# A change to a kernel

A Trainium2 kernel in raw Bass. Each change is traced through the code before it is run; then its result is given, and at the end why.

## The inputs

From the reference program:

~~~python
kernel_name = 'mk_prb_d1_jaxref_r8_dfd5ea'
_drawn_inputs = setup_inputs
def setup_inputs(seed: int=0):
    np.random.seed(seed)
    _w = jnp.asarray
    def _L0_attn_setup():
        import jax, jax.numpy as jnp
        import numpy as np
        NUM_HEADS = 16
        D_KV = 64
        NUM_BUCKETS = 32
        MAX_DISTANCE = 128
        def _relative_position_bucket(rel_pos, num_buckets=NUM_BUCKETS, max_distance=MAX_DISTANCE):
            nb = num_buckets // 2
            buckets = (rel_pos > 0).astype(jnp.int32) * nb
            rel = jnp.abs(rel_pos)
            max_exact = nb // 2
            is_small = rel < max_exact
            rel_if_large = max_exact + (jnp.log(jnp.maximum(rel, 1).astype(jnp.float32) / max_exact) / np.log(max_distance / max_exact) * (nb - max_exact)).astype(jnp.int32)
            rel_if_large = jnp.minimum(rel_if_large, nb - 1)
            return buckets + jnp.where(is_small, rel, rel_if_large)
        key = jax.random.key(seed)
        ks = jax.random.split(key, 6)
        B, S, D = (2, 256, 128)
        s = 1.0 / np.sqrt(D)
        return {'hidden_states': jax.random.normal(ks[0], (B, S, D), jnp.float32), 'Wq': jax.random.normal(ks[1], (D, NUM_HEADS * D_KV), jnp.float32) * s, 'Wk': jax.random.normal(ks[2], (D, NUM_HEADS * D_KV), jnp.float32) * s, 'Wv': jax.random.normal(ks[3], (D, NUM_HEADS * D_KV), jnp.float32) * s, 'Wo': jax.random.normal(ks[4], (NUM_HEADS * D_KV, D), jnp.float32) * s, 'rel_emb': jax.random.normal(ks[5], (NUM_BUCKETS, NUM_HEADS), jnp.float32)}
    _L0_attn_in = _L0_attn_setup()
    def _L0_ffn_setup():
        import jax, jax.numpy as jnp
        import numpy as np
        B, S, D, E, F = (2, 256, 128, 14, 256)
        key = jax.random.key(seed)
        k = jax.random.split(key, 4)
        h = jax.random.normal(k[0], (B, S, D), dtype=jnp.float32)
        router_w = jax.random.normal(k[1], (D, E), dtype=jnp.float32) * 0.02
        w1 = jax.random.uniform(k[2], (E, D, F), dtype=jnp.float32, minval=-1.0, maxval=1.0) * float(np.sqrt(6.0 / D))
        w2 = jax.random.uniform(k[3], (E, F, D), dtype=jnp.float32, minval=-1.0, maxval=1.0) * float(np.sqrt(6.0 / F))
        b1 = jnp.zeros((E, F), dtype=jnp.float32)
        b2 = jnp.zeros((E, D), dtype=jnp.float32)
        return {'h': h, 'router_w': router_w, 'w1': w1, 'b1': b1, 'w2': w2, 'b2': b2}
    _L0_ffn_in = _L0_ffn_setup()
    _d = {'L0_attn_hidden_states': _L0_attn_in['hidden_states'], 'L0_attn_Wq': _L0_attn_in['Wq'], 'L0_attn_Wk': _L0_attn_in['Wk'], 'L0_attn_Wv': _L0_attn_in['Wv'], 'L0_attn_Wo': _L0_attn_in['Wo'], 'L0_attn_rel_emb': _L0_attn_in['rel_emb'], 'L0_ffn_router_w': _L0_ffn_in['router_w'], 'L0_ffn_w1': _L0_ffn_in['w1'], 'L0_ffn_b1': _L0_ffn_in['b1'], 'L0_ffn_w2': _L0_ffn_in['w2'], 'L0_ffn_b2': _L0_ffn_in['b2']}
    _x0 = _d['L0_attn_hidden_states']
    _d['L0_attn_hidden_states'] = jax.random.normal(jax.random.fold_in(jax.random.key(seed), 1), (1, 2048, 128), dtype=_x0.dtype)
    del _x0
    return _d
def setup_inputs(seed=0):
    import zlib
    import numpy as np
    out = dict(_drawn_inputs(seed))
    spreads = {'L0_ffn_b1': (0.0, 0.8), 'L0_ffn_b2': (0.0, 0.8)}
    factors = {}
    for name, (base, spread) in spreads.items():
        noise = np.random.default_rng([zlib.crc32(name.encode()), seed]).standard_normal(out[name].shape)
        drawn = base * np.exp(spread * noise) if base else spread * noise
        out[name] = jnp.asarray(drawn.astype(out[name].dtype))
    for name, factor in factors.items():
        out[name] = (out[name] * factor).astype(out[name].dtype)
    return out
~~~

## The kernel

This version passes the check below. Parts that the changes do not touch are left out, as marked.

~~~python
from contextlib import ExitStack
import concourse.bass as bass
from concourse import mybir
F32 = mybir.dt.float32
F32R = mybir.dt.float32r
ALU = mybir.AluOpType
ACT = mybir.ActivationFunctionType
AX = mybir.AxisListType
P = 128
S = 2048
D = 128
H = 16
DH = 64
NB = 32
E = 14
F = 256
FH = F // P
T = S // P
QB = 512
CH = S // QB
TC = QB // P
PAIRS = H // 2
STEPS = T // 2
SLOT = CH * STEPS
RING = 4
FAR = 91
EPS = 1e-5
CREDIT = 2
LOW = -3.0e38
WE = 1280
WN = 512
TE = 1152
TN = 384
GW = WE + 2 * WN
PADS = 8
MT = (S + E * (P - 1)) // P
XG = -(-MT // TC)
IDENT, TRI, RANK, THR, TILES = GW, GW + P, GW + 2 * P, GW + 2 * P + E, GW + 2 * P + E + T
CW = TILES + MT
QK, VAL, MAX, MROW, OUT, SORTED = range(6)
DA = DH + 1
DO = D + 1
# ... lines 43 to 49 left out
        for place in range(3):
# ... lines 51 to 60 left out
FIRST_TASKS = slot_tasks(True)
TURN_TASKS = slot_tasks(False)
def final_tasks():
    steps = [[[t for t in place if t[0] == OUT] for place in step] for step in slot_tasks(False)]
    for m in range(XG):
        steps[10 + 2 * m][1].append((SORTED, m))
    return steps
def flat(steps):
    return [task for step in steps for place in step for task in place]
FINAL_TASKS = final_tasks()
PREP = len(flat(FIRST_TASKS))
TASKS = len(flat(TURN_TASKS))
OUTS = 2 * CH
QKS = max(n for n, t in enumerate(flat(TURN_TASKS)) if t[0] == QK) + 1
FIRST_QKS = max(n for n, t in enumerate(flat(FIRST_TASKS)) if t[0] == QK) + 1
def near_windows(c, j):
    found = []
    for z in range(2):
        kt = 2 * j + z
        if -1 <= kt - TC * c <= TC:
            right = kt - TC * c >= 2
            lo, hi = (-FAR + 1, 2 * P) if right else (-P, P + FAR - 1)
            off = P * kt - QB * c
            a, b = max(0, lo + off), min(QB, hi + off)
            found.append((z, a, b, int(right), a - off + P))
    return found
NEAR_STEPS = [(c, j) for c in range(CH) for j in range(STEPS) if near_windows(c, j)]
NEARS = len(NEAR_STEPS)
def right_based(c, j):
    return 2 * j - TC * c >= 2
def build(nc, x, wq, wk, wv, wo, rel_emb, router_w, w1, b1, w2, b2, consts, out):
    ctx = ExitStack()
    with ctx:
        def sb(name, shape, dt=F32):
            return ctx.enter_context(nc.sbuf_tensor(name, shape, dt))
        def sem(name):
            return ctx.enter_context(nc.semaphore(name))
        g_dram = nc.dram_tensor("bias_by_distance", (H, GW), F32, kind="Internal").ap()
        emax_dram = nc.dram_tensor("max_tables", (H, P, TE), F32, kind="Internal").ap()
        enear_dram = nc.dram_tensor("near_tables", (2, H, P, TN), F32, kind="Internal").ap()
        xs_dram = nc.dram_tensor("sorted_tokens", (MT * P, D), F32, kind="Internal").ap()
        ys_dram = nc.dram_tensor("sorted_outputs", (MT * P, D), F32, kind="Internal").ap()
        ident = sb("ident", [P, P])
        masks = sb("masks", [NB, GW])
        relb = sb("relb", [NB, H])
        wv_sb = sb("wv_sb", [P, H * DH])
        wide = sb("wide", [P, max(S + GW, MT * P)])
        g_sb = wide[0:H, S:S + GW]
        y = sb("y", [P, T, D])
        xn = sb("xn", [P, T, D])
        xnT = wide[:, 0:S]
        stats = sb("stats", [P, T, 6])
        mv = sb("mv", [P, T, 2])
        rstd = sb("rstd", [P, T])
        epst = sb("epst", [P, 1])
        unread = sb("unread", [P, 4])
# ... lines 117 to 119 left out
        k_hh = [sb(f"k_hh{p}", [P, S], F32R) for p in range(2)]
        k_l1 = [sb(f"k_l1{p}", [P, S], F32R) for p in range(2)]
        v_sb = [sb(f"v_sb{p}", [P, T, DA]) for p in range(2)]
        e_max = [sb(f"e_max{p}", [P, TE]) for p in range(2)]
        e_near = [sb(f"e_near{p}", [P, 2, TN]) for p in range(2)]
        mx = sb("mx", [P, T, CH])
        mcol = sb("mcol", [P, T])
        wait_carrier = sb("wait_carrier", [P, T * CH])
        mrow = sb("mrow", [T, P], F32R)
        probs = [sb(f"probs{r}", [P, 2, QB]) for r in range(RING)]
        rden = sb("rden", [P, 2])
        o_sb = sb("o_sb", [DA, S])
        wo_sb = sb("wo_sb", [DA, H + 1, DO])
        rw = sb("rw", [P, E])
        ones = sb("ones", [P, P])
        tri = sb("tri", [P, P])
        rank = sb("rank", [P, E])
        thr = sb("thr", [P, T])
        tnum = sb("tnum", [P, MT])
        lmax = sb("lmax", [P, T])
        less = sb("less", [P, T, E])
        expd = sb("expd", [P, T, E])
        total = sb("total", [P, T])
        gate = sb("gate", [P, T])
        top = sb("top", [P, T, E])
        ranked = sb("ranked", [P, T, E])
        best = sb("best", [P, T])
        hot = sb("hot", [P, T, E])
        seen = [sb(f"seen{p}", [P, PADS + T, E]) for p in range(2)]
        over = sb("over", [P, E, T])
        ntiles = [sb(f"ntiles{p}", [P, PADS + E]) for p in range(2)]
        base = sb("base", [P, E])
        place = sb("place", [P, T, E])
        place2 = sb("place2", [P, T, E])
        slotf = sb("slotf", [P, T])
        slot_u = sb("slot_u", [P, T], mybir.dt.uint32)
        before_j = sb("before_j", [P, MT, E])
        owner = sb("owner", [P, MT])
        owner2 = sb("owner2", [P, MT])
        owner_i = sb("owner_i", [P, MT], mybir.dt.int32)
        zeros = sb("zeros", [P, D])
        xs = sb("xs", [P, MT, D])
        xsT = wide[:, 0:MT * P]
        w1_sb = [sb(f"w1_sb{u}", [P, F]) for u in range(4)]
        w2_sb = [sb(f"w2_sb{u}", [P, FH, D]) for u in range(4)]
        b1_sb = sb("b1_sb", [P, E, FH])
        b2_sb = masks[0:1, 0:E * D].rearrange("p (e d) -> p e d", d=D)
        hid = [sb(f"hid{p}", [P, FH, P]) for p in range(2)]
        sc = [ctx.enter_context(nc.psum_tensor(f"sc{p}", [P, 2, QB], F32)) for p in range(2)]
        ob = [ctx.enter_context(nc.psum_tensor(f"ob{p}", [P, QB], F32)) for p in range(2)]
        mb = [ctx.enter_context(nc.psum_tensor(f"mb{p}", [P, QB], F32)) for p in range(2)]
# ... lines 171 to 174 left out
        biases_in = sem("biases_in")
        fixed_set = sem("fixed_set")
# ... lines 177 to 189 left out
        scores_ready = sem("scores_ready")
        near_added = sem("near_added")
        exp_done = sem("exp_done")
        probs_used = sem("probs_used")
        o_stored = sem("o_stored")
        rden_done = sem("rden_done")
        task_ready = sem("task_ready")
        task_done = sem("task_done")
        hi_done = sem("hi_done")
# ... lines 199 to 206 left out
        owners_done = sem("owners_done")
# ... lines 208 to 219 left out
        def task_bank(hh, k):
            return mb[(PREP + TASKS * hh + k) % 2]
        def tasks_before(g):
            return PREP + TASKS * g
        block = ctx.enter_context(nc.Block())
        @block.sync
        def _(sp):
            def load_w(par, h):
                sp.dma_start(wqk[:, par, 0:DH], wq[:, bass.ds(h * DH, DH)]).then_inc(w_in[par], 16)
                sp.dma_start(wqk[:, par, DH:2 * DH], wk[:, bass.ds(h * DH, DH)]).then_inc(w_in[par], 16)
            def skewed(first, n, base, width):
                return bass.AP(tensor=g_dram.tensor, offset=first * GW + base + P, ap=[[GW, n], [-1, P], [1, width]])
            def load_emax(par, h):
                sp.dma_start(e_max[par][:, :], emax_dram[bass.ds(h, 1)].rearrange("a p c -> (a p) c")).then_inc(emax_in[par], 16)
            def load_enear(par, h):
                for v in range(2):
                    sp.dma_start(e_near[par][:, v, :],
                                 enear_dram[v, bass.ds(h, 1)].rearrange("a p c -> (a p) c")).then_inc(enear_in[par], 16)
# ... lines 238 to 249 left out
            sp.dma_start(b1_sb[:, :, :], b1.rearrange("e (f p) -> p e f", p=P),
                         allow_slow_non_contiguous=True).then_inc(biases_in, 16)
            sp.wait_ge(fixed_set, FIXED)
            sp.dma_start(wo_sb[0:DH, 1:H + 1, 0:D], wo.rearrange("(h k) d -> k h d", k=DH)).then_inc(wo_in, 16)
            sp.dma_start(xs_dram.rearrange("(j p) d -> p j d", p=P),
                         zeros[:, :].unsqueeze(1).to_broadcast([P, MT, D])).then_inc(zeros_out, 16)
            sp.wait_ge(g_copied, 5)
            sp.dma_start(b2_sb[:, :, :], b2.unsqueeze(0)).then_inc(biases_in, 16)
            sp.dma_start(g_dram, g_sb[:, :]).then_inc(g_out, 16)
            sp.wait_ge(g_out, 16)
            for lo, n in ((0, 2), (2, H - 2)):
                sp.dma_start(emax_dram[lo:lo + n], skewed(lo, n, 0, TE)).then_inc(tables_out, 16)
                for v in range(2):
                    sp.dma_start(enear_dram[v, lo:lo + n], skewed(lo, n, WE + v * WN, TN)).then_inc(tables_out, 16)
# ... lines 264 to 269 left out
            def row_of_maxima(par, n):
                sp.wait_ge(task_done, n)
                sp.dma_start(q_m[par][DH:DH + 1, :].bitcast(F32), mrow[:, :].bitcast(F32)).then_inc(mrow_in, 16)
            row_of_maxima(0, PREP)
            def pair(i, last):
                for hh in range(2):
                    g = 2 * i + hh
                    sp.wait_ge(task_done, tasks_before(g))
                    if not last:
                        load_w(hh, g + 2)
                        load_emax(hh, g + 2)
                    if not (last and hh):
                        sp.wait_ge(probs_used, RING + SLOT * g)
                        load_enear(1 - hh, g + 1)
                        if last:
                            sp.wait_ge(scattered, 16 * T)
                            sp.dma_start(xs[:, :, :], xs_dram.rearrange("(j p) d -> p j d", p=P)).then_inc(xs_in, 16)
                        row_of_maxima(1 - hh, tasks_before(g) + flat(TURN_TASKS).index((MROW, 0)) + 1)
            with sp.Fori(0, PAIRS - 1) as i:
                pair(i, False)
# ... lines 290 to 295 left out
            def store_tiles(n, count):
                sp.wait_ge(e_copied, CREDIT + n + count)
                sp.dma_start(ys_dram[bass.ds(n * P, count * P), :].rearrange("(j p) d -> p j d", p=P),
                             xs[:, bass.ds(n, count), :]).then_inc(ys_out, 16)
# ... lines 300 to 328 left out
        def _(pe):
# ... lines 330 to 364 left out
            def scores(par, c, j, z, step):
                kt = 2 * j + z
                pe.matmul(sc[step % 2][:, z, :], k_hh[par][:, kt * P:(kt + 1) * P],
                          q_hl[par][:, c * QB:(c + 1) * QB], start=True, stop=False)
                mm = pe.matmul(sc[step % 2][:, z, :], k_l1[par][0:DA, kt * P:(kt + 1) * P],
                               q_m[par][0:DA, c * QB:(c + 1) * QB], start=False, stop=True)
                if z:
                    mm.then_inc(scores_ready, 1)
            pe.wait_ge(hot_done, 1)
            pe.wait_ge(fixed_set, FIXED)
            hotv = hot[:, :, :].rearrange("p t e -> p (t e)")
            pe.matmul(ob[1][:, 0:T * E], tri[:, :], hotv, start=True, stop=True)
            pe.matmul(ob[1][:, T * E:2 * T * E], ones[:, :], hotv, start=True, stop=True).then_inc(prefix_ready, 1)
            pe.transpose(ob[0][:, 0:P], ident[:, :], ident[:, :]).then_inc(probs_used, RING)
            pe.wait_ge(g_copied, 5)
            for k, (kind, n) in enumerate(flat(FIRST_TASKS)):
                if k >= 2:
                    pe.wait_ge(task_done, k - 1)
                prepare(0, kind, n, mb[k % 2], wv_sb[:, 0:DH], 32, FIRST_QKS, 1).then_inc(task_ready, 1)
            pe.wait_ge(mrow_in, 16)
            for z in range(2):
                scores(0, 0, 0, z, 0)
            pe.wait_ge(wo_in, 16)
            pe.wait_ge(slots_done, 1)
            def project(m, w, bank):
                for t in range(2):
                    q = (2 * m + t) * P
                    mm = pe.matmul(bank[:, t * DO:(t + 1) * DO], o_sb[:, q:q + P], w, start=True, stop=True)
                return mm
            def pair(i, last):
                for hh in range(2):
                    g = 2 * i + hh
                    final = last and hh == 1
                    done = [0]
                    def tasks(s, place):
                        for kind, m in (FINAL_TASKS if final else TURN_TASKS)[s][place]:
                            k = done[0]
                            bank = task_bank(hh, k)
                            pe.wait_ge(task_done, tasks_before(g) + k - 1)
                            if kind == OUT:
                                pe.wait_ge(o_stored, CREDIT + CH * g + (m // 2 + 1) % CH)
                                head = g if m // 2 == CH - 1 else g + 1
                                w = wo_sb[:, bass.ds(head, 1), :].rearrange("p a d -> p (a d)")
                                mm = project(m, w, bank)
                            elif kind == SORTED:
                                if m == 0:
                                    pe.wait_ge(xs_in, 16)
                                for t in range(TC * m, min(TC * (m + 1), MT)):
                                    mm = pe.transpose(bank[:, (t % TC) * P:(t % TC + 1) * P], xs[:, t, :], ident[:, :])
                            else:
                                wv_of_head = wv_sb[:, bass.ds((g + 1) * DH, DH)]
                                mm = prepare(1 - hh, kind, m, bank, wv_of_head, 32 * (i + 1 + hh),
                                             tasks_before(g) + QKS, g + 2)
                            mm.then_inc(task_ready, 1)
                            done[0] += 1
                    for s in range(SLOT):
                        c, j = s // STEPS, s % STEPS
                        n = SLOT * g + s
                        for z in range(2):
                            if not (final and s == SLOT - 1):
                                if z == 0:
                                    pe.wait_ge(exp_done, CREDIT - 1 + n)
                                if s == SLOT - 1:
                                    if z == 0:
                                        pe.wait_ge(mrow_in, 16 * (g + 2))
                                    scores(1 - hh, 0, 0, z, s + 1)
                                else:
                                    scores(hh, (s + 1) // STEPS, (s + 1) % STEPS, z, s + 1)
                            tasks(s, z)
                        pe.wait_ge(exp_done, CREDIT + n + 1)
                        if j == 0:
                            pe.wait_ge(o_stored, CREDIT - 1 + CH * g + c)
                        for z in range(2):
                            kt = 2 * j + z
                            mm = pe.matmul(ob[c % 2][0:DA, :], v_sb[hh][:, kt, :], probs[s % RING][:, z, :],
                                           start=(kt == 0), stop=(kt == T - 1))
                            if z:
                                mm.then_inc(probs_used, 1)
                            tasks(s, 2 + z)
            with pe.Fori(0, PAIRS - 1) as i:
                pair(i, False)
            pair(PAIRS - 1, True)
            pe.wait_ge(o_stored, CREDIT + CH * H)
            for half in range(2):
                pe.wait_ge(task_done, LAST_TASK + half - 1)
                project(2 * (CH - 1) + half, wo_sb[:, H, :], mb[(LAST_TASK + half) % 2]).then_inc(task_ready, 1)
            pe.wait_ge(task_done, LAST_TASK + 2)
            def hidden(u, n, count):
                pe.wait_ge(tile_in[u], count)
                for f in range(FH):
                    mm = pe.matmul(sc[u % 2][:, 0, f * P:(f + 1) * P], w1_sb[u][:, f * P:(f + 1) * P],
                                   xsT[:, bass.ds(n * P, P)], start=True, stop=True)
                mm.then_inc(h_ready, 1)
            def outputs(u, n):
                e = pe.value_load(owner_i[0:1, bass.ds(n, 1)], min_val=0, max_val=E - 1)
# ... lines 460 to 476 left out
        def _(act):
# ... lines 478 to 480 left out
            for c in range(CH):
                act.wait_ge(xt_ready, c + 1)
                act.activation(xnT[:, c * QB:(c + 1) * QB], sc[c // 2][:, c % 2, :], ACT.Copy).then_inc(xt_copied, 1)
            act.wait_ge(route, 2)
            act.activation(expd[:, :, :], less[:, :, :], ACT.Exp).then_inc(route_exp, 1)
            def parts(par, n, bank):
                cols = slice(n * QB, (n + 1) * QB)
                act.activation(q_m[par][0:DH, cols], bank[0:DH, :], ACT.Copy)
                act.activation(k_hh[par][DH:P, cols], bank[DH:P, :], ACT.Copy)
                act.activation(k_hh[par][0:DH, cols], bank[DH:P, :], ACT.Copy).then_inc(hi_done, 1)
            def exponentials(par, c, j, n, s, near_count):
                if near_windows(c, j):
                    act.wait_ge(near_added, near_count)
                else:
                    act.wait_ge(scores_ready, n + 1)
                act.wait_ge(probs_used, n + 1)
                bias = e_near[par][:, 0, 0:1] if right_based(c, j) else 0.0
                act.activation(probs[s % RING][:, :, :], sc[s % 2][:, :, :], ACT.Exp, bias=bias).then_inc(exp_done, 1)
            for k, (kind, m) in enumerate(flat(FIRST_TASKS)):
                if kind == QK:
                    act.wait_ge(task_ready, k + 1)
                    parts(0, m, mb[k % 2])
            act.activation(unread[:, 0:1], epst[:, 0:1], ACT.Exp).then_inc(exp_done, CREDIT)
            act.activation(unread[:, 2:3], epst[:, 0:1], ACT.Exp).then_inc(o_stored, CREDIT)
            exponentials(0, 0, 0, 0, 0, 1)
            def pair(i, last):
                for hh in range(2):
                    g = 2 * i + hh
                    final = last and hh == 1
                    done = [0]
                    def tasks(s, place):
                        for kind, m in (FINAL_TASKS if final else TURN_TASKS)[s][place]:
                            if kind == QK:
                                act.wait_ge(task_ready, tasks_before(g) + done[0] + 1)
                                parts(1 - hh, m, task_bank(hh, done[0]))
                            done[0] += 1
                    for s in range(SLOT):
                        tasks(s, 0)
                        if not (final and s == SLOT - 1):
                            if s == SLOT - 1:
                                c, j, par, head = 0, 0, 1 - hh, g + 1
                            else:
                                c, j, par, head = (s + 1) // STEPS, (s + 1) % STEPS, hh, g
                            count = sum(1 for q in NEAR_STEPS if q <= (c, j))
                            exponentials(par, c, j, SLOT * g + s + 1, s + 1, NEARS * head + count)
                        for place in range(1, 4):
                            tasks(s, place)
                        if s % STEPS == STEPS - 1:
                            c = s // STEPS
                            act.wait_ge(probs_used, RING + SLOT * g + s + 1)
                            act.activation(o_sb[:, c * QB:(c + 1) * QB], ob[c % 2][0:DA, :], ACT.Copy).then_inc(o_stored, 1)
            with act.Fori(0, PAIRS - 1) as i:
                pair(i, False)
            pair(PAIRS - 1, True)
            def gelu(u, n):
                e = act.value_load(owner_i[0:1, bass.ds(n, 1)], min_val=0, max_val=E - 1)
                act.wait_ge(h_ready, n + 1)
                for f in range(FH):
                    a = act.activation(hid[u % 2][:, f, :], sc[u % 2][:, 0, f * P:(f + 1) * P], ACT.Gelu,
                                       bias=b1_sb[:, bass.ds(e, 1), f:f + 1].rearrange("p a f -> p (a f)"))
                a.then_inc(h_done, 1)
# ... lines 542 to 547 left out
        def _(dve):
            for p in range(2):
                dve.memset(k_l1[p][DH:DA, :].bitcast(F32), 1.0).then_inc(fixed_set, 1)
                dve.memset(v_sb[p][:, :, DH:DA], 1.0).then_inc(fixed_set, 1)
            dve.memset(wo_sb[:, :, :], 0.0).then_inc(fixed_set, 1)
            dve.wait_ge(fixed_set, 5)
            dve.memset(wo_sb[DH:DA, :, D:DO], 1.0).then_inc(fixed_set, 1)
            dve.memset(epst[:, :], EPS).then_inc(fixed_set, 1)
            dve.memset(ones[:, :], 1.0).then_inc(fixed_set, 1)
            dve.memset(zeros[:, :], 0.0).then_inc(fixed_set, 1)
            dve.memset(o_sb[0:DH, :], 0.0).then_inc(fixed_set, 1)
            dve.memset(o_sb[DH:DA, :], 1.0).then_inc(fixed_set, 1)
            for p in range(2):
                dve.memset(seen[p][:, 0:PADS, :], 0.0).then_inc(fixed_set, 1)
                dve.memset(ntiles[p][:, 0:PADS], 0.0).then_inc(fixed_set, 1)
            def router():
                step = [0]
                def done(ins):
                    step[0] += 1
                    ins.then_inc(route, 1)
                def spread(ap):
                    return ap.unsqueeze(2).to_broadcast([P, T, E])
# ... lines 570 to 639 left out
            for t in range(T):
                dve.tensor_scalar(xn[:, t, :], y[:, t, :], mv[:, t, 0:1], rstd[:, t:t + 1],
                                  ALU.subtract, ALU.mult).then_inc(xn_done, 1)
            for n in range(5):
                a, b = n * QB, min(GW, (n + 1) * QB)
                dve.wait_ge(g_ready, n + 1)
                dve.tensor_copy(g_sb[:, a:b], mb[n % 2][0:H, 0:b - a]).then_inc(g_copied, 1)
            router()
            def task(par, kind, m, number, bank, hi_count, head, e_count, outs):
                dve.wait_ge(task_ready, number + 1)
                if kind == QK:
                    cols = slice(m * QB, (m + 1) * QB)
                    dve.wait_ge(hi_done, hi_count)
                    dve.tensor_copy(q_hl[par][0:DH, cols], q_m[par][0:DH, cols].bitcast(F32))
                    dve.tensor_tensor(q_hl[par][DH:P, cols], bank[0:DH, :], q_m[par][0:DH, cols].bitcast(F32), ALU.subtract)
                    dve.tensor_tensor(k_l1[par][0:DH, cols], bank[DH:P, :], k_hh[par][DH:P, cols].bitcast(F32),
                                      ALU.subtract).then_inc(task_done, 1)
                elif kind == SORTED:
                    n = min(TC * (m + 1), MT) - TC * m
                    dve.tensor_copy(xsT[:, QB * m:QB * m + n * P], bank[:, 0:n * P]).then_inc(task_done, 1)
                elif kind == VAL:
                    dve.tensor_copy(v_sb[par][:, TC * m:TC * (m + 1), 0:DH],
                                    bank[:, 0:TC * DH].rearrange("p (t d) -> p t d", d=DH)).then_inc(task_done, 1)
                elif kind == MAX:
                    t, b = m // CH, m % CH
                    off = QB * b - P * t
                    if m == 0:
                        dve.wait_ge(emax_in[par], e_count)
                    slot = mx[:, t, b:b + 1]
                    if off <= -QB - P:
                        dve.tensor_reduce(slot, bank[:, :], AX.X, ALU.max).then_inc(task_done, 1)
                    elif off >= 2 * P:
                        dve.tensor_scalar(bank[:, :], bank[:, :], e_max[par][:, TE - 1:TE], None, ALU.add, ALU.max,
                                          accum_out=slot).then_inc(task_done, 1)
                    else:
                        dve.memset(wait_carrier[:, m:m + 1], 0.0)
                        dve.tensor_tensor_reduce(bank[:, :], bank[:, :], e_max[par][:, off + QB:off + 2 * QB],
                                                 1.0, LOW, ALU.add, ALU.max, accum_out=slot).then_inc(task_done, 1)
                    if m == CH * T - 1:
                        dve.wait_ge(task_done, number + 1)
                        dve.tensor_reduce(mcol[:, :], mx[:, :, :], AX.X, ALU.max).then_inc(mcol_done, 1)
                elif kind == MROW:
                    dve.wait_ge(mrow_in, 16 * head)
                    dve.tensor_scalar(mrow[:, :], bank[0:T, 0:P], -1.0, None, ALU.mult).then_inc(task_done, 1)
                else:
                    dve.wait_ge(task_done, number)
                    rows = bank[:, 0:2 * DO].rearrange("p (t d) -> p t d", d=DO)
                    dve.reciprocal(rden[:, :], rows[:, :, D]).then_inc(rden_done, 1)
                    dve.wait_ge(rden_done, outs)
                    for t in range(2):
                        tt = dve.scalar_tensor_tensor(out=y[:, 2 * m + t, :], in0=rows[:, t, 0:D], scalar=rden[:, t:t + 1],
                                                      in1=y[:, 2 * m + t, :], op0=ALU.mult, op1=ALU.add)
                    tt.then_inc(task_done, 1)
            for k, (kind, m) in enumerate(flat(FIRST_TASKS)):
                task(0, kind, m, k, mb[k % 2], m + 1, 0, 16, 0)
            def near(par, c, j, n, s, e_count):
                if not near_windows(c, j):
                    return
                dve.wait_ge(scores_ready, n + 1)
                if (c, j) == (0, 0):
                    dve.wait_ge(enear_in[par], e_count)
                for z, a, b, version, col in near_windows(c, j):
                    tt = dve.tensor_tensor(sc[s % 2][:, z, a:b], sc[s % 2][:, z, a:b],
                                           e_near[par][:, version, col:col + b - a], ALU.add)
                tt.then_inc(near_added, 1)
            near(0, 0, 0, 0, 0, 32)
            def pair(i, last):
                for hh in range(2):
                    g = 2 * i + hh
                    final = last and hh == 1
                    done, outs = [0], [0]
                    def tasks(s, place):
                        for kind, m in (FINAL_TASKS if final else TURN_TASKS)[s][place]:
                            outs[0] += kind == OUT
                            task(1 - hh, kind, m, tasks_before(g) + done[0], task_bank(hh, done[0]),
                                 CH * (g + 1) + m + 1, g + 1, 16 * (i + 1 + hh), OUTS * g + outs[0])
                            done[0] += 1
                    for s in range(SLOT):
                        tasks(s, 0)
                        if not (final and s == SLOT - 1):
                            if s == SLOT - 1:
                                c, j, par = 0, 0, 1 - hh
                            else:
                                c, j, par = (s + 1) // STEPS, (s + 1) % STEPS, hh
                            near(par, c, j, SLOT * g + s + 1, s + 1, 32 * (i + 1 + (s == SLOT - 1 and hh)))
                        for place in range(1, 4):
                            tasks(s, place)
            with dve.Fori(0, PAIRS - 1) as i:
                pair(i, False)
# ... lines 729 to 741 left out
            for t in range(T):
                dve.wait_ge(gathered[t // TC], 16 * TC)
                dve.scalar_tensor_tensor(out=y[:, t, :], in0=xn[:, t, :], scalar=gate[:, t:t + 1], in1=y[:, t, :],
                                         op0=ALU.mult, op1=ALU.add).then_inc(y_done, 1)
LAST_TASK = PREP + TASKS * (H - 1) + len(flat(FINAL_TASKS))
FIXED = 15
def constants():
    import numpy as np
    def bucket(rel):
        first = [0, 1, 2, 3, 4, 5, 6, 7, 8, 12, 16, 23, 32, 46, 64, FAR]
        half = NB // 2
        return half * (rel > 0) + int(np.searchsorted(first, abs(rel), side="right")) - 1
    c = np.zeros((P, CW), np.float32)
    left, right = NB // 2 - 1, NB - 1
    for n in range(WE):
        c[bucket(n - WE // 2), n] += 1
        c[left, n] -= 1
    for version, base in enumerate((left, right)):
        for n in range(WN):
            c[bucket(WN // 2 - n), WE + version * WN + n] += 1
            c[base, WE + version * WN + n] -= 1
    c[:, IDENT:TRI] = np.eye(P, dtype=np.float32)
    c[:, TRI:RANK] = np.triu(np.ones((P, P), np.float32))
    c[:, RANK:THR] = E - np.arange(E)
    c[:, THR:TILES] = P * np.arange(T)
    c[:, TILES:CW] = np.arange(MT)
    return c
_INS = ["L0_attn_hidden_states", "L0_attn_Wq", "L0_attn_Wk", "L0_attn_Wv", "L0_attn_Wo", "L0_attn_rel_emb",
        "L0_ffn_router_w", "L0_ffn_w1", "L0_ffn_b1", "L0_ffn_w2", "L0_ffn_b2"]
def kernel(**inputs):
# ... lines 772 to 776 left out
    for name in _INS + ["constants"]:
        a = constants() if name == "constants" else np.ascontiguousarray(inputs[name])
        arrays[f"in_{name}"] = a
        args.append(nc.dram_tensor(f"in_{name}", a.shape, mybir.dt.from_np(a.dtype), kind="ExternalInput").ap())
    out = nc.dram_tensor("out_0", (1, S, D), F32, kind="ExternalOutput").ap()
# ... lines 782 to 785 left out
~~~

## The check

Each version is built for the chip and then run in the instruction-level simulator with its race detector on. The run must end, and the outputs must be finite and agree with the reference within bounds. A version can fail by a data race, a semaphore race, a deadlock, NaN or inf, wrong values, a read of memory that it has not written, or a refusal by the build. The simulator fills memory that was never written with NaN and refuses most reads of bytes that still belong to an earlier tile.

## Change 1, to the kernel above

~~~diff
--- before.py
+++ after.py
@@ -22,7 +22,7 @@
 PAIRS = H // 2
 STEPS = T // 2
 SLOT = CH * STEPS
-RING = 4
+RING = 2
 FAR = 91
 EPS = 1e-5
 CREDIT = 2
@@ -84,8 +84,15 @@
             a, b = max(0, lo + off), min(QB, hi + off)
             found.append((z, a, b, int(right), a - off + P))
     return found
+def split_rule(c, j):
+    return not near_windows(c, j)
 NEAR_STEPS = [(c, j) for c in range(CH) for j in range(STEPS) if near_windows(c, j)]
 NEARS = len(NEAR_STEPS)
+SPLIT = [(c, j) for c in range(CH) for j in range(STEPS) if split_rule(c, j)]
+SPLITS = len(SPLIT)
+assert (CH - 1, STEPS - 1) not in SPLIT
+def splits_to(c, j):
+    return sum(1 for q in SPLIT if q <= (c, j))
 def right_based(c, j):
     return 2 * j - TC * c >= 2
 def build(nc, x, wq, wk, wv, wo, rel_emb, router_w, w1, b1, w2, b2, consts, out):
@@ -101,13 +108,13 @@
         xs_dram = nc.dram_tensor("sorted_tokens", (MT * P, D), F32, kind="Internal").ap()
         ys_dram = nc.dram_tensor("sorted_outputs", (MT * P, D), F32, kind="Internal").ap()
         ident = sb("ident", [P, P])
-        masks = sb("masks", [NB, GW])
         relb = sb("relb", [NB, H])
         wv_sb = sb("wv_sb", [P, H * DH])
         wide = sb("wide", [P, max(S + GW, MT * P)])
         g_sb = wide[0:H, S:S + GW]
         y = sb("y", [P, T, D])
-        xn = sb("xn", [P, T, D])
+        xs = sb("xs", [P, MT, D])
+        xn = xs[:, 0:T, :]
         xnT = wide[:, 0:S]
         stats = sb("stats", [P, T, 6])
         mv = sb("mv", [P, T, 2])
@@ -120,13 +127,19 @@
         k_hh = [sb(f"k_hh{p}", [P, S], F32R) for p in range(2)]
         k_l1 = [sb(f"k_l1{p}", [P, S], F32R) for p in range(2)]
         v_sb = [sb(f"v_sb{p}", [P, T, DA]) for p in range(2)]
-        e_max = [sb(f"e_max{p}", [P, TE]) for p in range(2)]
+        v_h1 = [sb(f"v_h1{p}", [P, T, DA], F32R) for p in range(2)]
+        v_lo = [sb(f"v_lo{p}", [P, T, DH], F32R) for p in range(2)]
+        max_tables = sb("max_tables_sb", [P, 2 * TE])
+        e_max = [max_tables[:, p * TE:(p + 1) * TE] for p in range(2)]
+        masks = max_tables[0:NB, 0:GW]
         e_near = [sb(f"e_near{p}", [P, 2, TN]) for p in range(2)]
         mx = sb("mx", [P, T, CH])
         mcol = sb("mcol", [P, T])
         wait_carrier = sb("wait_carrier", [P, T * CH])
         mrow = sb("mrow", [T, P], F32R)
         probs = [sb(f"probs{r}", [P, 2, QB]) for r in range(RING)]
+        p_hi = [sb(f"p_hi{r}", [P, 2, QB], F32R) for r in range(RING)]
+        p_lo = [sb(f"p_lo{r}", [P, 2, QB], F32R) for r in range(RING)]
         rden = sb("rden", [P, 2])
         o_sb = sb("o_sb", [DA, S])
         wo_sb = sb("wo_sb", [DA, H + 1, DO])
@@ -137,20 +150,16 @@
         thr = sb("thr", [P, T])
         tnum = sb("tnum", [P, MT])
         lmax = sb("lmax", [P, T])
-        less = sb("less", [P, T, E])
-        expd = sb("expd", [P, T, E])
+        less, expd, top, ranked, place, place2, over = (
+            xs[:, :, :].rearrange("p j d -> p (j d)")[:, T * D + n * T * E:T * D + (n + 1) * T * E].rearrange(
+                "p (a b) -> p a b", b=T if n == 6 else E) for n in range(7))
         total = sb("total", [P, T])
         gate = sb("gate", [P, T])
-        top = sb("top", [P, T, E])
-        ranked = sb("ranked", [P, T, E])
         best = sb("best", [P, T])
         hot = sb("hot", [P, T, E])
         seen = [sb(f"seen{p}", [P, PADS + T, E]) for p in range(2)]
-        over = sb("over", [P, E, T])
         ntiles = [sb(f"ntiles{p}", [P, PADS + E]) for p in range(2)]
         base = sb("base", [P, E])
-        place = sb("place", [P, T, E])
-        place2 = sb("place2", [P, T, E])
         slotf = sb("slotf", [P, T])
         slot_u = sb("slot_u", [P, T], mybir.dt.uint32)
         before_j = sb("before_j", [P, MT, E])
@@ -158,13 +167,12 @@
         owner2 = sb("owner2", [P, MT])
         owner_i = sb("owner_i", [P, MT], mybir.dt.int32)
         zeros = sb("zeros", [P, D])
-        xs = sb("xs", [P, MT, D])
         xsT = wide[:, 0:MT * P]
         w1_sb = [sb(f"w1_sb{u}", [P, F]) for u in range(4)]
         w2_sb = [sb(f"w2_sb{u}", [P, FH, D]) for u in range(4)]
         b1_sb = sb("b1_sb", [P, E, FH])
-        b2_sb = masks[0:1, 0:E * D].rearrange("p (e d) -> p e d", d=D)
-        hid = [sb(f"hid{p}", [P, FH, P]) for p in range(2)]
+        b2_sb = max_tables[0:1, 0:E * D].rearrange("p (e d) -> p e d", d=D)
+        hid = [probs[p][:, 0, 0:F].rearrange("p (f q) -> p f q", q=P) for p in range(2)]
         sc = [ctx.enter_context(nc.psum_tensor(f"sc{p}", [P, 2, QB], F32)) for p in range(2)]
         ob = [ctx.enter_context(nc.psum_tensor(f"ob{p}", [P, QB], F32)) for p in range(2)]
         mb = [ctx.enter_context(nc.psum_tensor(f"mb{p}", [P, QB], F32)) for p in range(2)]
@@ -190,6 +198,8 @@
         scores_ready = sem("scores_ready")
         near_added = sem("near_added")
         exp_done = sem("exp_done")
+        p_hi_done = sem("p_hi_done")
+        p_lo_done = sem("p_lo_done")
         probs_used = sem("probs_used")
         o_stored = sem("o_stored")
         rden_done = sem("rden_done")
@@ -254,7 +264,6 @@
             sp.dma_start(xs_dram.rearrange("(j p) d -> p j d", p=P),
                          zeros[:, :].unsqueeze(1).to_broadcast([P, MT, D])).then_inc(zeros_out, 16)
             sp.wait_ge(g_copied, 5)
-            sp.dma_start(b2_sb[:, :, :], b2.unsqueeze(0)).then_inc(biases_in, 16)
             sp.dma_start(g_dram, g_sb[:, :]).then_inc(g_out, 16)
             sp.wait_ge(g_out, 16)
             for lo, n in ((0, 2), (2, H - 2)):
@@ -278,11 +287,14 @@
                     if not last:
                         load_w(hh, g + 2)
                         load_emax(hh, g + 2)
+                    if last and hh:
+                        sp.dma_start(b2_sb[:, :, :], b2.unsqueeze(0)).then_inc(biases_in, 16)
                     if not (last and hh):
                         sp.wait_ge(probs_used, RING + SLOT * g)
                         load_enear(1 - hh, g + 1)
                         if last:
                             sp.wait_ge(scattered, 16 * T)
+                            sp.wait_ge(owners_done, 1)
                             sp.dma_start(xs[:, :, :], xs_dram.rearrange("(j p) d -> p j d", p=P)).then_inc(xs_in, 16)
                         row_of_maxima(1 - hh, tasks_before(g) + flat(TURN_TASKS).index((MROW, 0)) + 1)
             with sp.Fori(0, PAIRS - 1) as i:
@@ -375,7 +387,7 @@
             hotv = hot[:, :, :].rearrange("p t e -> p (t e)")
             pe.matmul(ob[1][:, 0:T * E], tri[:, :], hotv, start=True, stop=True)
             pe.matmul(ob[1][:, T * E:2 * T * E], ones[:, :], hotv, start=True, stop=True).then_inc(prefix_ready, 1)
-            pe.transpose(ob[0][:, 0:P], ident[:, :], ident[:, :]).then_inc(probs_used, RING)
+            pe.transpose(ob[0][:, 0:P], ident[:, :], ident[:, :]).then_inc(probs_used, RING - 1)
             pe.wait_ge(g_copied, 5)
             for k, (kind, n) in enumerate(flat(FIRST_TASKS)):
                 if k >= 2:
@@ -386,6 +398,27 @@
                 scores(0, 0, 0, z, 0)
             pe.wait_ge(wo_in, 16)
             pe.wait_ge(slots_done, 1)
+            pe.matmul(ob[1][0:DA, :], ones[:, 0:DA], ident[:, :].unsqueeze(1).to_broadcast([P, TC, P]),
+                      start=True, stop=False)
+            def values(par, c, j, n, g):
+                r = (STEPS * c + j) % RING
+                if j == 0:
+                    pe.wait_ge(o_stored, CREDIT - 1 + CH * g + c)
+                if (c, j) in SPLIT:
+                    pe.wait_ge(p_lo_done, SPLITS * g + splits_to(c, j))
+                else:
+                    pe.wait_ge(exp_done, CREDIT + n + 1)
+                for z in range(2):
+                    kt = 2 * j + z
+                    if (c, j) in SPLIT:
+                        terms = [(v_h1, p_hi), (v_h1, p_lo), (v_lo, p_hi)]
+                    else:
+                        terms = [(v_sb, probs)]
+                    for k, (v, p) in enumerate(terms):
+                        rows = DH if v is v_lo else DA
+                        mm = pe.matmul(ob[c % 2][0:rows, :], v[par][:, kt, :], p[r][:, z, :],
+                                       start=(kt == 0 and k == 0), stop=(kt == T - 1 and k == len(terms) - 1))
+                mm.then_inc(probs_used, 1)
             def project(m, w, bank):
                 for t in range(2):
                     q = (2 * m + t) * P
@@ -418,7 +451,6 @@
                             mm.then_inc(task_ready, 1)
                             done[0] += 1
                     for s in range(SLOT):
-                        c, j = s // STEPS, s % STEPS
                         n = SLOT * g + s
                         for z in range(2):
                             if not (final and s == SLOT - 1):
@@ -431,19 +463,16 @@
                                 else:
                                     scores(hh, (s + 1) // STEPS, (s + 1) % STEPS, z, s + 1)
                             tasks(s, z)
-                        pe.wait_ge(exp_done, CREDIT + n + 1)
-                        if j == 0:
-                            pe.wait_ge(o_stored, CREDIT - 1 + CH * g + c)
-                        for z in range(2):
-                            kt = 2 * j + z
-                            mm = pe.matmul(ob[c % 2][0:DA, :], v_sb[hh][:, kt, :], probs[s % RING][:, z, :],
-                                           start=(kt == 0), stop=(kt == T - 1))
-                            if z:
-                                mm.then_inc(probs_used, 1)
-                            tasks(s, 2 + z)
+                        if s == 0:
+                            values(1 - hh, CH - 1, STEPS - 1, n - 1, g - 1)
+                        else:
+                            values(hh, (s - 1) // STEPS, (s - 1) % STEPS, n - 1, g)
+                        for place in range(2, 4):
+                            tasks(s, place)
             with pe.Fori(0, PAIRS - 1) as i:
                 pair(i, False)
             pair(PAIRS - 1, True)
+            values(1, CH - 1, STEPS - 1, SLOT * H - 1, H - 1)
             pe.wait_ge(o_stored, CREDIT + CH * H)
             for half in range(2):
                 pe.wait_ge(task_done, LAST_TASK + half - 1)
@@ -488,6 +517,17 @@
                 act.activation(q_m[par][0:DH, cols], bank[0:DH, :], ACT.Copy)
                 act.activation(k_hh[par][DH:P, cols], bank[DH:P, :], ACT.Copy)
                 act.activation(k_hh[par][0:DH, cols], bank[DH:P, :], ACT.Copy).then_inc(hi_done, 1)
+            def high_values(par, n, bank):
+                act.activation(v_h1[par][:, TC * n:TC * (n + 1), 0:DH],
+                               bank[:, 0:TC * DH].rearrange("p (t d) -> p t d", d=DH), ACT.Copy).then_inc(hi_done, 1)
+            def high_probs(c, j, n):
+                if (c, j) in SPLIT:
+                    act.wait_ge(exp_done, CREDIT + n + 1)
+                    r = (STEPS * c + j) % RING
+                    act.activation(p_hi[r][:, :, :], probs[r][:, :, :], ACT.Copy).then_inc(p_hi_done, 1)
+            def store(c, used):
+                act.wait_ge(probs_used, used)
+                act.activation(o_sb[:, c * QB:(c + 1) * QB], ob[c % 2][0:DA, :], ACT.Copy).then_inc(o_stored, 1)
             def exponentials(par, c, j, n, s, near_count):
                 if near_windows(c, j):
                     act.wait_ge(near_added, near_count)
@@ -500,8 +540,11 @@
                 if kind == QK:
                     act.wait_ge(task_ready, k + 1)
                     parts(0, m, mb[k % 2])
+                if kind == VAL:
+                    act.wait_ge(task_ready, k + 1)
+                    high_values(0, m, mb[k % 2])
             act.activation(unread[:, 0:1], epst[:, 0:1], ACT.Exp).then_inc(exp_done, CREDIT)
-            act.activation(unread[:, 2:3], epst[:, 0:1], ACT.Exp).then_inc(o_stored, CREDIT)
+            act.activation(unread[:, 2:3], epst[:, 0:1], ACT.Exp).then_inc(o_stored, CREDIT - 1)
             exponentials(0, 0, 0, 0, 0, 1)
             def pair(i, last):
                 for hh in range(2):
@@ -513,9 +556,13 @@
                             if kind == QK:
                                 act.wait_ge(task_ready, tasks_before(g) + done[0] + 1)
                                 parts(1 - hh, m, task_bank(hh, done[0]))
+                            if kind == VAL:
+                                act.wait_ge(task_ready, tasks_before(g) + done[0] + 1)
+                                high_values(1 - hh, m, task_bank(hh, done[0]))
                             done[0] += 1
                     for s in range(SLOT):
                         tasks(s, 0)
+                        high_probs(s // STEPS, s % STEPS, SLOT * g + s)
                         if not (final and s == SLOT - 1):
                             if s == SLOT - 1:
                                 c, j, par, head = 0, 0, 1 - hh, g + 1
@@ -525,13 +572,12 @@
                             exponentials(par, c, j, SLOT * g + s + 1, s + 1, NEARS * head + count)
                         for place in range(1, 4):
                             tasks(s, place)
-                        if s % STEPS == STEPS - 1:
-                            c = s // STEPS
-                            act.wait_ge(probs_used, RING + SLOT * g + s + 1)
-                            act.activation(o_sb[:, c * QB:(c + 1) * QB], ob[c % 2][0:DA, :], ACT.Copy).then_inc(o_stored, 1)
+                        if s % STEPS == 0:
+                            store((s // STEPS - 1) % CH, RING + SLOT * g + s)
             with act.Fori(0, PAIRS - 1) as i:
                 pair(i, False)
             pair(PAIRS - 1, True)
+            store(CH - 1, RING + SLOT * H)
             def gelu(u, n):
                 e = act.value_load(owner_i[0:1, bass.ds(n, 1)], min_val=0, max_val=E - 1)
                 act.wait_ge(h_ready, n + 1)
@@ -549,14 +595,15 @@
             for p in range(2):
                 dve.memset(k_l1[p][DH:DA, :].bitcast(F32), 1.0).then_inc(fixed_set, 1)
                 dve.memset(v_sb[p][:, :, DH:DA], 1.0).then_inc(fixed_set, 1)
+                dve.memset(v_h1[p][:, :, DH:DA].bitcast(F32), 1.0).then_inc(fixed_set, 1)
+            dve.memset(v_sb[1][:, :, 0:DH], 0.0).then_inc(fixed_set, 1)
+            dve.memset(probs[RING - 1][:, :, :], 0.0).then_inc(fixed_set, 1)
             dve.memset(wo_sb[:, :, :], 0.0).then_inc(fixed_set, 1)
-            dve.wait_ge(fixed_set, 5)
+            dve.wait_ge(fixed_set, 9)
             dve.memset(wo_sb[DH:DA, :, D:DO], 1.0).then_inc(fixed_set, 1)
             dve.memset(epst[:, :], EPS).then_inc(fixed_set, 1)
             dve.memset(ones[:, :], 1.0).then_inc(fixed_set, 1)
             dve.memset(zeros[:, :], 0.0).then_inc(fixed_set, 1)
-            dve.memset(o_sb[0:DH, :], 0.0).then_inc(fixed_set, 1)
-            dve.memset(o_sb[DH:DA, :], 1.0).then_inc(fixed_set, 1)
             for p in range(2):
                 dve.memset(seen[p][:, 0:PADS, :], 0.0).then_inc(fixed_set, 1)
                 dve.memset(ntiles[p][:, 0:PADS], 0.0).then_inc(fixed_set, 1)
@@ -645,11 +692,11 @@
                 dve.wait_ge(g_ready, n + 1)
                 dve.tensor_copy(g_sb[:, a:b], mb[n % 2][0:H, 0:b - a]).then_inc(g_copied, 1)
             router()
-            def task(par, kind, m, number, bank, hi_count, head, e_count, outs):
+            def task(par, kind, m, number, bank, hi_before, head, e_count, outs):
                 dve.wait_ge(task_ready, number + 1)
                 if kind == QK:
                     cols = slice(m * QB, (m + 1) * QB)
-                    dve.wait_ge(hi_done, hi_count)
+                    dve.wait_ge(hi_done, hi_before + 2 * m + 1)
                     dve.tensor_copy(q_hl[par][0:DH, cols], q_m[par][0:DH, cols].bitcast(F32))
                     dve.tensor_tensor(q_hl[par][DH:P, cols], bank[0:DH, :], q_m[par][0:DH, cols].bitcast(F32), ALU.subtract)
                     dve.tensor_tensor(k_l1[par][0:DH, cols], bank[DH:P, :], k_hh[par][DH:P, cols].bitcast(F32),
@@ -658,8 +705,12 @@
                     n = min(TC * (m + 1), MT) - TC * m
                     dve.tensor_copy(xsT[:, QB * m:QB * m + n * P], bank[:, 0:n * P]).then_inc(task_done, 1)
                 elif kind == VAL:
-                    dve.tensor_copy(v_sb[par][:, TC * m:TC * (m + 1), 0:DH],
-                                    bank[:, 0:TC * DH].rearrange("p (t d) -> p t d", d=DH)).then_inc(task_done, 1)
+                    tiles = slice(TC * m, TC * (m + 1))
+                    v = bank[:, 0:TC * DH].rearrange("p (t d) -> p t d", d=DH)
+                    dve.wait_ge(hi_done, hi_before + 2 * m + 2)
+                    dve.tensor_copy(v_sb[par][:, tiles, 0:DH], v)
+                    dve.tensor_tensor(v_lo[par][:, tiles, :], v, v_h1[par][:, tiles, 0:DH].bitcast(F32),
+                                      ALU.subtract).then_inc(task_done, 1)
                 elif kind == MAX:
                     t, b = m // CH, m % CH
                     off = QB * b - P * t
@@ -691,7 +742,7 @@
                                                       in1=y[:, 2 * m + t, :], op0=ALU.mult, op1=ALU.add)
                     tt.then_inc(task_done, 1)
             for k, (kind, m) in enumerate(flat(FIRST_TASKS)):
-                task(0, kind, m, k, mb[k % 2], m + 1, 0, 16, 0)
+                task(0, kind, m, k, mb[k % 2], 0, 0, 16, 0)
             def near(par, c, j, n, s, e_count):
                 if not near_windows(c, j):
                     return
@@ -703,6 +754,12 @@
                                            e_near[par][:, version, col:col + b - a], ALU.add)
                 tt.then_inc(near_added, 1)
             near(0, 0, 0, 0, 0, 32)
+            def low_probs(c, j, g):
+                if (c, j) in SPLIT:
+                    r = (STEPS * c + j) % RING
+                    dve.wait_ge(p_hi_done, SPLITS * g + splits_to(c, j))
+                    dve.tensor_tensor(p_lo[r][:, :, :], probs[r][:, :, :], p_hi[r][:, :, :].bitcast(F32),
+                                      ALU.subtract).then_inc(p_lo_done, 1)
             def pair(i, last):
                 for hh in range(2):
                     g = 2 * i + hh
@@ -712,7 +769,7 @@
                         for kind, m in (FINAL_TASKS if final else TURN_TASKS)[s][place]:
                             outs[0] += kind == OUT
                             task(1 - hh, kind, m, tasks_before(g) + done[0], task_bank(hh, done[0]),
-                                 CH * (g + 1) + m + 1, g + 1, 16 * (i + 1 + hh), OUTS * g + outs[0])
+                                 2 * CH * (g + 1), g + 1, 16 * (i + 1 + hh), OUTS * g + outs[0])
                             done[0] += 1
                     for s in range(SLOT):
                         tasks(s, 0)
@@ -722,7 +779,9 @@
                             else:
                                 c, j, par = (s + 1) // STEPS, (s + 1) % STEPS, hh
                             near(par, c, j, SLOT * g + s + 1, s + 1, 32 * (i + 1 + (s == SLOT - 1 and hh)))
-                        for place in range(1, 4):
+                        tasks(s, 1)
+                        low_probs(s // STEPS, s % STEPS, g)
+                        for place in range(2, 4):
                             tasks(s, place)
             with dve.Fori(0, PAIRS - 1) as i:
                 pair(i, False)
@@ -744,7 +803,7 @@
                 dve.scalar_tensor_tensor(out=y[:, t, :], in0=xn[:, t, :], scalar=gate[:, t:t + 1], in1=y[:, t, :],
                                          op0=ALU.mult, op1=ALU.add).then_inc(y_done, 1)
 LAST_TASK = PREP + TASKS * (H - 1) + len(flat(FINAL_TASKS))
-FIXED = 15
+FIXED = 17
 def constants():
     import numpy as np
     def bucket(rel):
~~~

### Trace

1. The hunks in order:
- `RING` goes from 4 to 2.
- `SPLIT`, `SPLITS`, `splits_to` are added, with an assert.
- `masks` becomes a view of `max_tables`; `xn` a view of `xs`; `e_max` becomes two views.
- `v_h1`, `v_lo`, `p_hi`, `p_lo` are new F32R tensors.
- Seven router buffers move into `xs` behind column `T * D`. `b2_sb` moves into `max_tables`, `hid` into `probs`.
- Semaphores `p_hi_done`, `p_lo_done` are new.
- The `b2` load moves to the last turn; the `xs` load also waits on `owners_done`.
- PE: `probs_used` starts at `RING - 1`, a seed matmul goes to `ob[1]`, and `values` runs one step late.
- ACT: `high_values`, `high_probs`, `store`; `o_stored` starts at `CREDIT - 1`.
- DVE: memsets, `FIXED = 17`, new `hi_done` counts, VAL writes `v_lo`, `low_probs`.

2. Constants and views. MT = (2048 + 14*127)//128 = 29. GW = 2304 = 2*TE, so `masks` fits `max_tables` exactly. The seven buffers take 7*224 = 1568 words after word 2048, ending at 3616, against 29*128 = 3712. `over` is index 6 and gets b=T, giving [P, 14, 16] as before. `b2_sb` needs 1792 of 2304 words. `hid` needs 256 of 512. All are inside.

3. Space, bytes per partition. Removed: `masks` 9216, two `e_max` 9216, `xn` 8192, two `probs` 8192, seven router buffers 6272, `hid` 2048; total 43136. Added: `max_tables` 9216, `v_h1` 8320, `v_lo` 8192, `p_hi` and `p_lo` 16384; total 42112. The sum falls by 1024 bytes from a layout that was accepted, and the count of small tensors falls too.

4. `fixed_set`. Three memsets per p give 6, `v_sb[1]` 7, `probs[1]` 8, `wo_sb` 9, matching `wait_ge(fixed_set, 9)`. Then `wo_sb` ones, `epst`, `ones`, `zeros` give 13, and the pads 17. `FIXED = 17` agrees.

5. `probs_used`. The transpose gives 1, and `values(n=-1)` makes 2, so the count after `values(n)` is n+3. `exponentials(n)` waits for n+1, meaning `values(n-2)` is done, which is the last reader of `probs[n%2]`, or on a split step has waited for `low_probs`, which is. The sync queue's `RING + SLOT * g` = 2+32g means `values(32g-1)` is done, hence all of head g-1 has been exponentiated and `e_near[1-hh]` is free. The last store wants 514; the count is 1 + 512 + 1 = 514.

6. The seed. What does `values(1, 3, 7, -1, -1)` read? `v_sb[1]` tiles 14 and 15 (zeros and a ones column) and `probs[1]` (zeros), all set under `fixed_set`. Its exp wait is CREDIT + 0 = 2, met by the ACT credit. It adds 0 to `ob[1][0:65]`, which the `ones` by `ident` matmul set to 1 with `start=True`. `ob[1]` was read for the prefix before `slots_done`, which PE waits on. `store(3, 2)` puts ones in `o_sb` chunk 3; OUT with head 0 then uses zero weights with denominator 1, so y gains zero. Chunks 0 to 2 of `o_sb` are stored before the OUT waits let them be read, so the removed memsets are not missed.

7. `o_stored`. Start 1; store of the seed 2; chunk 0 gives 3. OUT for chunk 0 waits 2+4g+1 = 3, for chunk 3 of the previous head 2+4g. `values` at j=0 waits 1+4g+c: c=1 wants 2 (the seed in `ob[1]` has been read), c=2 wants 3 (chunk 0 read), g=1, c=0 wants 5 (chunk 2 read). End: 1 + 1 + 64 = 66 = CREDIT + CH*H.

8. Does the delayed `values` close a circle? In step n ACT does place 0, `high_probs(n)`, then `exponentials(n+1)`, which needs `values(n-1)`. PE issues that after places 0 and 1 of step n, and it needs `low_probs(n-1)`, issued by DVE in step n-1. PE's task k waits for task k-2's completion. A place-0 QK or VAL gets its ACT half before `exponentials(n+1)`. Trouble could come from several tasks in place 1, or from an OUT of chunk c at step 8c+8 in place 0 or 1, because `store` now needs `values` of that same step. `slot_tasks` is left out, so the placement cannot be settled.

9. `hi_done`. QK m waits 2m+1, VAL m waits 2m+2, with base 8(g+1) in turn g: 8 increments per head. This fits the order QK0, VAL0, QK1, VAL1. That order is also in `slot_tasks`. `FIRST_QKS` is computed as a maximum index, which accommodates an interleaving but does not prove it.

10. Split chain. `p_hi_done` and `p_lo_done` grow by SPLITS per head, and waits use `SPLITS * g + splits_to(c, j)`. ACT writes `p_hi[r]` after its wait for `exp_done` CREDIT+n+1, which exp n supplies. `p_hi[r]` was last read by `values(n-2)`, already waited for by exp n. DVE writes `p_lo[r]` after `p_hi_done`, so it inherits that order. `probs[r]` is not rewritten before `values(n)`, which waited for `p_lo_done`. (3,7): kt=14 is 2 from 12, near, so the assert holds.

11. Matmul terms. `v_h1`*`p_hi` + `v_h1`*`p_lo` + `v_lo`*`p_hi` loses only lo*lo. The ones column exists in `v_h1`, so row 64 sums hi+lo. The first matmul of each chunk has 65 rows with `start=True`, clearing quadrants 0 to 2. For chunks 0 to 2 the last matmul covers 64 rows with `stop=True`, so row 64 sees no stop. The Trainium skill's PSUM page says `last_mm` has no observable effect, so the data is right. Both operands of every term share a dtype. The seed's moving operand has 4*128 = 512 free elements, equal to its output's, though its pattern has one more dimension.

12. VAL. ACT writes `v_h1` from the bank after `task_ready`; DVE reads the bank after `hi_done`, so the two do not meet in one bank; PE reuses it after `task_done`. The late `values` at turn start reads tiles 14 and 15 of `v_sb[1-hh]`, which only VAL 3 overwrites. A VAL 3 issued after it has its `task_ready` after those matmuls, since the tensor-engine page has matmuls completing in program order.

13. Aliases. `e_max` loads come after `g_out`, which follows `g_copied` 5, so PE has read `masks`. `b2` is loaded after `tasks_before(15)`; the final turn has only OUT and SORTED, so no MAX reads the tables. The `xs` load waits for `scattered` 16*T and `owners_done`, so `xn` has been sent and the router buffers are finished, as far as the router's order (left out) allows. `xn` at the end is read after `gathered`; the gathers themselves are left out. `hid` is written after `store(CH - 1, 514)`, hence after the last read of `probs`.

14. Weighing. Every printed count closes. The riskiest new access is `p_lo`/`probs[r]` reuse in a ring of two, closed by `act.wait_ge(probs_used, n + 1)` together with `pe.wait_ge(p_lo_done, ...)`. Remaining doubt lies in the unseen task order (a deadlock if it does not fit) and in the builder's view of the 65-column F32R and broadcast operands. The forecast is a pass.

Verdict before the run: it passes the check (chance of passing: 74 in 100).

### Result

The version failed with a data race.

~~~text
PsumBankConflict: PSUM bank conflict (core 0): PE WRITE(sc0) and the earlier Activation READ(sc0) both use PSUM bank 0, partitions 0-31, and nothing orders them: the earlier instruction is Activation instruction #25 and engine PE is only synchronized with Activation instructions through #23.
Prior Instruction I-3537 : ACT Activation wait:S[probs_used]>=1 out=[dt.float32@probs0_set:[[1024, 128], [1, 1024]]] in=[dt.float32@sc0_set:[[1024, 128], [1, 1024]], 0, 1, 0] func=ActivationFunctionType.Exp  update:S[exp_done]++1
Current Instruction I-753 :  PE Matmult wait:S[exp_done]>=R[PE_tmp_732] out=[dt.float32@sc0_set:[[1024, 128], [1, 512]]] in=[dt.float32r@q_hl0_set:[[2048, 128], [1, 512]], dt.float32r@k_hh0_set+512:[[2048, 128], [1, 128]]] start_tensor_calc=True stop_tensor_calc=False tile_size=(128, 128) tile_position=(0, 0) 
~~~

## Trying a fix

The earlier read is exponential 0: its `probs_used` wait of 1 is n+1 for n=0, and it takes `sc0`. The Matmult that PE issues with an `exp_done` wait is the score of step 2, written to `sc[2 % 2]` in step n=1. That wait, `CREDIT - 1 + n`, is 2, and ACT's credit alone supplies 2; exponential 0 makes it 3. In general exponential n-1 brings `CREDIT + n`, one above the wait. Before the change, step n-1 closed the gap with `pe.wait_ge(exp_done, CREDIT + n + 1)` in front of its value matmuls. The change moved these into `values`, one step late, so by then PE has counted only through exponential n-2. The score wait must itself count `CREDIT + n`. The same line serves the turn boundary, so one edit covers both banks; undoing the delay is unnecessary.

~~~diff
--- before.py
+++ after.py
@@ -456,5 +456,5 @@
                             if not (final and s == SLOT - 1):
                                 if z == 0:
-                                    pe.wait_ge(exp_done, CREDIT - 1 + n)
+                                    pe.wait_ge(exp_done, CREDIT + n)
                                 if s == SLOT - 1:
                                     if z == 0:
~~~

With `CREDIT + n`, step 1 waits for 3, which only exponential 0 supplies, and every later score follows the last read of its bank. No circle arises from this wait: exponential n-1 needs the scores issued in step n-2 and `values(n-3)`, issued there too. Step 0 still starts on the credit of 2. The remaining risk is the left-out task order: an OUT placed before the later `store` could deadlock, a fault this race would have hidden. Chance of passing: 77 in 100.

The patched version stopped with an error in the simulator.

~~~text
RuntimeError: Attempt to read from psum tensor ob0 but that data is in the middle of an accumulation group. 
~~~

### A second try, on top of the first

The run shows the first fault gone: the score race is cured, and another fault that it hid now shows. The read of `ob0` is likely ACT's `store` of chunk 0, which takes rows 0 to 64. Chunk 0 ends at (0, 7), with kt 14 and 15, far from the diagonal and so in `SPLIT`. There `stop` falls on the last term, `(v_lo, p_hi)`, with only `DH` = 64 rows, while `start` was given on 65. Row 64, the denominator, therefore never sees a stop. Step 11 noticed this and dismissed it because the chip ignores the flag, but the simulator tracks it. Chunks 1 and 2 end likewise; chunk 3 ends unsplit, as did the seed. The closing matmul has to cover all `DA` rows, so `(v_h1, p_lo)` should come last.

~~~diff
--- before.py
+++ after.py
@@ -412,5 +412,5 @@
                     kt = 2 * j + z
                     if (c, j) in SPLIT:
-                        terms = [(v_h1, p_hi), (v_h1, p_lo), (v_lo, p_hi)]
+                        terms = [(v_h1, p_hi), (v_lo, p_hi), (v_h1, p_lo)]
                     else:
                         terms = [(v_sb, probs)]
~~~

Both the opening and the closing term now span 65 rows, so every row read by `store` has been stopped, in chunks 0 to 2 alike. The sum keeps the same three products; only rounding order moves. No count or space changes, and `p_lo_done` is still waited for before all terms. The doubt left is in later code not yet reached: the placement of OUT tasks around `store`, and the aliases `hid`, `xn` and `b2_sb`. Chance of passing: 80 in 100.

The patched version passed the check.

The run confirms that both hunks together pass; it was not run on a chip. Try 1 alone got past the race, while the second hunk was not run without the first. The score wait cures a real race and adds no more order than the bank needs. The reorder keeps the three products and satisfies the simulator's group tracking; on hardware it changes only the order in which the products are added, so it answers the simulator's rule and not a fault of the chip. The second message names no reading instruction, but the order of terms is all that differs between the stopped run and the passing one. "must itself count" is too strong: a wait for that count closing step n-1 would also do. The delay and the split stay.

## Why change 1 failed

Two rules decide. The first message gives one: accesses by two engines to one PSUM bank and partitions need an order. The Trainium skill's PSUM page says that two engines on one bank and quadrant at once collide, with wrong reads. A chip would be exposed too, whenever timing lets the two overlap, or lets the write come first; not run on a chip.

The second is the simulator's: a read is refused while any row that it takes lies in an open accumulation group. Before the change, start and stop fell on the same 65 rows. By the same page `last_mm` has no observable effect on hardware, so the old order of terms left right data there.

The trace in hindsight. No step visited `pe.wait_ge(exp_done, CREDIT - 1 + n)`. Steps 5, 6 and 10 followed `probs`, `ob` and the split buffers, but never asked who frees `sc`. Step 14 then claimed "Every printed count closes", which is false, and called the reuse of `p_lo` and `probs[r]` the riskiest access, when the access left without an order was to `sc`. Step 9 says that its order of QK and VAL is also in `slot_tasks`; those lines are not printed, so that was an inference.

The diff printed the evidence: it deletes the `exp_done` wait from the step's end, and `values` puts it back for a step one earlier, or on a split step a `p_lo_done` wait that proves the same exponential. Step 8 treated the delay only as a possible circle of waits; it did not ask which guarantee had moved.

Step 11 found the row without a stop and rightly judged the data, but the check is the simulator, which refuses to read an open group. The chip's indifference to the flag could not settle the forecast. The recounts of `fixed_set`, `probs_used` and `o_stored` in steps 4, 5 and 7 hold. The circle that step 8 left open did not occur: the patched version ran to its end.

To carry over. When a consumer is moved later on an in-order queue, recheck every instruction on that queue that relied on the consumer's wait for its order, and do not count initial credits as completed reads. When terms are added to an accumulation, see that no row that is read is left in an open group.
